# Transformer block: self-attention, convolutional cross-attention, quantised gated feed-forward

A Trainium2 kernel in raw Bass, and a series of changes to it. Each change is traced through the code, then its result is given.

The kernel splits fp32 data into fp16 high and low parts for TensorE, runs masked softmax attention over eight batches, then a 16-head causal convolution and a gated feed-forward whose weights are decoded from codes. For the convolution, `store_taps` and `load_toeplitz` pass the taps through the DRAM tensor `kscr` into Toeplitz blocks `T32`, while Vector (`m = 0`) and GpSimd (`m = 1`) form each head's pairwise products. Heads below `WIDE` keep fp32 products in `KV32`, a four-slot ring in `arena`; later heads go through the two-slot `kvp` and are split into the fp16 ring `KV`. `convolve` multiplies block by products on TensorE, and ScalarE's `conv_out` moves the result to `Ys`. Hand-placed semaphores order all of this: `s_kv` counts products, `s_y` finished convolutions, `s_ys` evacuations and `s_qkl` the query and key splits.

## The inputs

The reference program's inputs, by name, type and shape:

~~~text
x: float32 [8, 128, 256]
ctx_2048: float32 [8, 128, 256]
L0_attn_Wq: float32 [256, 256]
L0_attn_Wk: float32 [256, 256]
L0_attn_Wv: float32 [256, 256]
L0_attn_Wo: float32 [256, 256]
L0_xattn_ssm_kernel: float32 [16, 256]
L0_xattn_D: float32 [16]
L0_ffn_gate_W_packed: int32 [2048, 128]
L0_ffn_gate_scales: float32 [2048, 8]
L0_ffn_up_W_packed: int32 [2048, 128]
L0_ffn_up_scales: float32 [2048, 8]
L0_ffn_down_W_packed: int32 [256, 1024]
L0_ffn_down_scales: float32 [256, 64]
~~~

## The kernel

This version passes the check below. Parts that the changes do not touch are left out, as marked.

~~~python
from contextlib import ExitStack
import concourse.bass as bass
from concourse import mybir
F32, F16, BF16, I32 = mybir.dt.float32, mybir.dt.float16, mybir.dt.bfloat16, mybir.dt.int32
F8, U8 = mybir.dt.float8e4, mybir.dt.uint8
ACT = mybir.ActivationFunctionType
ALU = mybir.AluOpType
AX = mybir.AxisListType
P = 128
B = 8
D = 256
CHUNKS = D // P
H = 16
DH = D // H
HD = 8
NPAIR = 5
NUNIQ = 36
WIDE = 10
NSLOT = 8
DIAG = 11
YROW = 52
MLP = 2048
STEPS = MLP // D
UNITS = STEPS * 4
RW = 4
HALF = 512
EPS = 1e-5
SCALE = 1.0 / 128 ** 0.5
NEG = -1.0e30
W_GAIN = 16.0
MAX_GAIN = 8.0
DECODE_GAIN = 2.0 ** 6 * W_GAIN
UP_SCALE = 1.0 / W_GAIN
def build(nc, x_d, ctx_d, wqkv_d, wo_d, ker_d, skip_d, gu_scale_d, down_scale_d, codes_d, out_d):
    scr = nc.dram_tensor("qk_scratch", (2, 2, 2, DH, H, HALF), F16, kind="Internal").ap()
    kscr = nc.dram_tensor("kscr", (H, 384), F32, kind="Internal").ap()
    ctx = ExitStack()
    with ctx:
        def sb(name, shape, dt=F32):
            return ctx.enter_context(nc.sbuf_tensor(name, shape, dt))
        def sem(name):
            return ctx.enter_context(nc.semaphore(name))
        def view(ap, dims, offset=0):
            return bass.AP(ap.tensor, ap.offset + offset, [list(ap.ap[0])] + [list(d) for d in dims])
        X = sb("X", [P, B, D])
        XN = sb("XN", [P, B, D])
        xTh = sb("xTh", [P, CHUNKS, B * P], F16)
        xTl = sb("xTl", [P, CHUNKS, B * P], F16)
        w16 = sb("w16", [P, 2, CHUNKS, 3, D], F16)
        wqkvh, wqkvl = w16[:, 0], w16[:, 1]
        W32 = w16[:, :, :, :, :].rearrange("p a b c d -> p (a b c d)").bitcast(F32).rearrange("p (n w) -> p n w", n=2)
        wo = sb("wo", [P, CHUNKS, D])
        Ys = sb("Ys", [P, H, 2, B, YROW])
        arena = sb("arena", [P, 9728])
        kx = arena[:, 0:3072].rearrange("p (m b h i) -> p m b h i", m=2, b=B, h=H)
        KVR = 4
        KV = arena[:, 3072:5632].bitcast(F16).rearrange("p (r m s n) -> p r m s n", r=KVR, m=2, s=2)
        T = arena[:, 5632:9728].bitcast(F16).rearrange("p (h l s) -> p h l s", h=H, s=2)
        T32 = arena[:, 5632:9728].rearrange("p (h l) -> p h l", h=H)
        KV32 = arena[:, 3072:5632].rearrange("p (r m n) -> p r m n", r=KVR, m=2)
        KPR = 2
        kvp = sb("kvp", [P, KPR, 2, 320])
        taps = sb("taps", [H, 384])
        taps16 = sb("taps16", [H, 384, 2], F16)
        Z = arena[:, 0:4096].rearrange("p (r n) -> p r n", r=2)
        spare = XN[:, :, :].rearrange("p b d -> p (b d)")
        xh32 = xTh[:, :, :].rearrange("p c t -> p (c t)").bitcast(F32)
        xl32 = xTl[:, :, :].rearrange("p c t -> p (c t)").bitcast(F32)
        SOON = 2
        def codes(j):
            return (spare[:, 0:768] if j < SOON else arena[:, 5632 + 768 * (j % 2):6400 + 768 * (j % 2)]).bitcast(I32)
        def scales(j):
            return spare[:, 768:1536] if j < SOON else arena[:, 7168 + 768 * (j % 2):7936 + 768 * (j % 2)]
        def bits(j):
            return (xh32[:, 0:384] if j < SOON else arena[:, 8704:9088]).bitcast(I32)
        def bits2(j):
            return (xl32[:, 0:768] if j < SOON else arena[:, 4608:5376]).bitcast(I32)
        Wa = sb("Wa", [P, 4, 2, 768], F16)
        Wb = sb("Wb", [P, 4, 2, 768], F16)
        Wh = [Wa[:, 0], Wa[:, 1], Wb[:, 0], Wb[:, 1]]
        Wl = [Wa[:, 2], Wa[:, 3], Wb[:, 2], Wb[:, 3]]
        wqkv32 = Wb[:, :, :, :].rearrange("p a b c -> p (a b c)").bitcast(F32)[:, 0:1536].rearrange(
            "p (c w n) -> p c w n", c=CHUNKS, w=3)
        QK = sb("QK", [P, 2, 2, H // 2, HALF], F16)
        late = QK[:, 0].rearrange("p a b c -> p (a b c)").bitcast(F32)
        VR = 4
        val = late[:, 0:2048].rearrange("p (r t) -> p r t", r=VR)
        IR = 4
        ih = late[:, 2048:3072].bitcast(F16).rearrange("p (r t) -> p r t", r=IR)
        il = late[:, 3072:4096].bitcast(F16).rearrange("p (r t) -> p r t", r=IR)
        vaug = sb("vaug", [P, B, H, DH + 1])
        PR = 4
        PT = sb("PT", [P, PR, 4, P])
# ... lines 94 to 105 left out
        R = sb("R", [P, 2, 2 * H, HD])
# ... lines 107 to 126 left out
        psum = ctx.enter_context(nc.psum_tensor("bank", [P, 8, 512], F32))
# ... lines 128 to 180 left out
        CONV_EARLY = 8
        EARLY = 4
        DECODE_AHEAD = 7
        WARM = (13, 2, 1)
        ORDER = ([(j, n, g) for g in range(2) for j in range(EARLY) for n in range(2)]
                 + [(j, n, g) for j in range(EARLY, STEPS) for n in range(2) for g in range(2)])
        last_of = {j: u for u, (j, _, _) in enumerate(ORDER)}
        def late_decode(u, at):
            j, rest = divmod(u - at + DECODE_AHEAD, 4)
            return [j] if rest == 0 and EARLY <= j < STEPS else []
        def lo_done(u):
            return (s_ilv, u + 1) if u < 2 * EARLY - 1 else (s_il, u - 2 * EARLY + 2)
        def prod(h, m):
            return KV32[:, h % KVR, m, :] if h < WIDE else kvp[:, h % KPR, m, :]
        def conv_bank(h, lc):
            return bank[2 + (2 * h + lc) % 4] if h < CONV_EARLY else bank[6 + lc]
        def head_group(g):
            return g % 2, [4 * (g // 2) + j for j in range(4)]
        def load_codes(q, j):
            r = j % 2
            if j == 0:
                q.wait_ge(s_xt, 4)
            if j == SOON:
                for lc in range(2):
                    q.wait_ge(s_y[lc], H)
            before = j - 1 if j < SOON else j - 2
            if before >= 0:
                q.wait_ge(s_w32, 2 * (before + 1))
            q.dma_start(codes(j), codes_d[j]).then_inc(s_code[r], 16)
            q.dma_start(scales(j)[:, 0:512], bass.AP(
                gu_scale_d.tensor, gu_scale_d.offset + j * 8 * 512,
                [[512, 8], [0, 16], [1, 512]])).then_inc(s_code[r], 16)
            q.dma_start(scales(j)[:, 512:768], bass.AP(
                down_scale_d.tensor, down_scale_d.offset + j * 8 * D,
                [[D, 8], [0, 16], [1, D]])).then_inc(s_code[r], 16)
        @block.sync
        def _(sp):
            def load_x(pr, n):
                sp.dma_start(X[:, 2 * pr:2 * pr + 2 * n, :],
                             x_d[2 * pr:2 * pr + 2 * n].rearrange("b t d -> t b d")).then_inc(s_x[pr], 16)
            def load_w(w):
                sp.dma_start(wqkv32[:, :, w, :],
                             wqkv_d[w].rearrange("(c p) n -> p c n", p=P)).then_inc(s_w[w], 16)
            def load_ctx(m):
                sp.dma_start(kx[:, m], ctx_d[m]).then_inc(s_ctx[m], 16)
            def load_skip():
                sp.dma_start(taps[:, :], ker_d).then_inc(s_skip, 16)
                sp.dma_start(skip[:, :], bass.AP(skip_d.tensor, skip_d.offset,
                                                 [[1, H], [1, 1]])).then_inc(s_skip, 16)
            def store_taps():
                sp.wait_ge(s_tap, 3)
                sp.dma_start(kscr[WIDE:H], taps16[WIDE:H, :, :].rearrange("h l s -> h (l s)").bitcast(F32)).then_inc(s_kscr, 16)
                sp.dma_start(kscr[0:WIDE], taps[0:WIDE, :]).then_inc(s_kscr, 16)
            def load_toeplitz(g):
                sp.wait_ge(s_kscr, 32)
                sp.dma_start(T32[:, 8 * g:8 * g + 8, :],
                             bass.AP(kscr.tensor, kscr.offset + 1 + 8 * g * 384,
                                     [[1, P], [384, 8], [1, D]])).then_inc(s_toep[g], 16)
            def load_wo():
                sp.dma_start(wo[:, :, :], wo_d.rearrange("(c p) n -> p c n", p=P)).then_inc(s_w[3], 16)
            def fill_minus():
                sp.wait_ge(s_const, 2)
                for g in range(2):
                    for par in range(2):
                        sp.dma_start(QK[64 * par + 48:64 * par + 50, g, 1],
                                     view(minus, [[0, H // 2], [1, HALF]])).then_inc(s_minus, 16)
            def store_qk(g, k, m):
                sp.wait_ge(s_qkl, 4 * g + 2 * k + m + 1)
                for part in range(2):
                    sp.dma_start(scr[g, k, part, :, 8 * m:8 * m + 8],
                                 nat[g][k][:, m, part, :]).then_inc(s_scr[2 * g + k], 16)
            def pack_qk(g, k):
                sp.wait_ge(s_scr[2 * g + k], 64)
                for par in range(2):
                    for first, parts, row in ((0, 2, 0), (0, 1, 32)) if k == 0 else ((0, 1, 0), (0, 2, 16)):
                        src = scr[g, k, first:first + parts, :, par::2].rearrange("s d h t -> (s d) h t")
                        rows = 64 * par + row
                        sp.dma_start(QK[rows:rows + 16 * parts, g, k, :, :],
                                     src).then_inc(s_pack[g][k], 16)
            def max_rows(b):
                sp.wait_ge(s_mt, b + 1)
                for par in range(2):
                    rows = 64 * par + 48
                    sp.dma_start(QK[rows:rows + 2, b // 4, 0, :, P * (b % 4):P * (b % 4) + P],
                                 mT[H * par:H * par + H, b % 2, :]).then_inc(s_rows[b % 2], 16)
            def early_codes(j):
                load_codes(sp, j)
            load_x(0, 1)
            load_x(1, 1)
# ... lines 270 to 307 left out
            for b, n in ((0, 2), (2, 2), (4, 2), (6, 1)):
                sp.wait_ge(s_fin, b + n)
                sp.dma_start(out_d[b:b + n].rearrange("b t d -> t b d"), XN[:, b:b + n, :]).then_inc(s_out, 16)
            sp.wait_ge(s_out, 16 * 5)
        @block.gpsimd
        def _(pool):
            g_ = nc.gpsimd
            z = [0]
            def own(ins):
                z[0] += 1
                ins.then_inc(s_zero, 1)
                pool.wait_ge(s_zero, z[0])
            own(g_.memset(ident[:, :], 0.0))
            g_.affine_select(out=ident[:, :], in_=ident[:, :], compare_op=ALU.not_equal, fill=1.0, base=0,
# ... lines 322 to 325 left out
            def rstds(ln, n0, n):
                if ln == 0:
                    own(g_.tensor_scalar(veps[:, n0:n0 + n], mv[:, n0:n0 + n, 1], EPS, None, ALU.add))
                    g_.tensor_tensor(rstd[:, n0:n0 + n], veps[:, n0:n0 + n], nhalf[:, n0:n0 + n],
                                     ALU.pow).then_inc(s_rstd[ln], n)
                else:
                    own(g_.tensor_tensor(rstd[:, n0:n0 + n], veps[:, n0:n0 + n], nhalf[:, n0:n0 + n], ALU.pow))
                    g_.tensor_scalar(shift[:, n0:n0 + 1], mv[:, n0:n0 + 1, 0], rstd[:, n0:n0 + 1], -1.0,
                                     ALU.mult, ALU.mult).then_inc(s_rstd[ln], 1)
            def rstd_x(n0, n):
                pool.wait_ge(s_mv[0], n0 + n)
                rstds(0, n0, n)
            def make_ones():
                g_.memset(vaug[:, :, :, DH:DH + 1], 1.0).then_inc(s_const, 1)
# ... lines 340 to 344 left out
            for m, keep, base in ((above, ALU.is_ge, 0), (below, ALU.is_ge, -1)):
                sign = 1 if m is above else -1
                own(g_.memset(m[:, :], 0.0))
                for rows in half:
                    own(g_.affine_select(out=m[rows, :], in_=m[rows, :], compare_op=keep, fill=NEG, base=base,
                                         pattern=[[-sign, 65]], channel_multiplier=sign))
            own(g_.memset(identb[:, :], 0.0))
            g_.affine_select(out=identb[:, :], in_=identb[:, :], compare_op=ALU.not_equal, fill=1.0, base=0,
                             pattern=[[-1, P]], channel_multiplier=1).then_inc(s_const, 1)
            def products(h):
                m = 1
                if h >= KPR + WIDE:
                    pool.wait_ge(s_kvl[1], h - KPR - WIDE + 1)
                elif KVR <= h < WIDE:
                    pool.wait_ge(s_y[1], h - KVR + 1)
                a = kx[:, m, :, h, :]
                g_.tensor_tensor(
                    view(prod(h, m), [[40, B], [8, NPAIR], [1, HD]]),
                    view(a, [[12 * H, B], [0, NPAIR], [1, HD]]),
                    view(a, [[12 * H, B], [1, NPAIR], [1, HD]]), ALU.mult).then_inc(s_kv[1], 1)
            def kv_lo(h):
                pool.wait_ge(s_kvh, h - WIDE + 1)
                g_.tensor_tensor(KV[:, h % KVR, 1, 1, :], kvp[:, h % KPR, 1, :], KV[:, h % KVR, 1, 0, :],
                                 ALU.subtract).then_inc(s_kvl[1], 1)
            pool.wait_ge(s_ctx[1], 16)
            for h in range(KPR):
                products(h)
            own(g_.memset(later[:, :], 1.0))
            g_.affine_select(out=later[:, :], in_=later[:, :], compare_op=ALU.is_gt, fill=0.0, base=0,
                             pattern=[[-1, P]], channel_multiplier=1).then_inc(s_const, 1)
# ... lines 375 to 380 left out
            def max_pieces(b):
                r = b % 2
                pool.wait_ge(s_mhi, b + 1)
                hi = view(mp[:, r], [[16, 2], [4, 2], [1, 4]])
                lo = view(mp[:, r], [[16, 2], [4, 2], [1, 4]], 8)
                by_half = [[4, 2], [8, 2], [1, 4]]
                g_.tensor_tensor(lo, view(ms[:, r], by_half), hi, ALU.subtract).then_inc(s_mch, 1)
            def conv_products(b, lc):
                r = b % 2
                if lc == 0:
                    pool.wait_ge(s_qx, b + 1)
                    if b >= 2:
                        pool.wait_ge(s_r, 2 * (b - 1))
                if b == 0:
                    pool.wait_ge(s_wrap, 8)
                rows, convolved, q = 1024 * lc, YROW * (B * lc + b), 16 * H * lc
                every = [2 * B * YROW, H]
                g_.tensor_tensor(view(Z[:, r], [[64, H], [1, NPAIR], [NSLOT, HD]], rows),
                                 view(Ys[:, 0, 0], [every, [DIAG, NPAIR], [1, HD]], convolved),
                                 view(qx[:, r], [[16, H], [1, NPAIR], [1, HD]], q), ALU.mult).then_inc(s_z, 1)
                g_.tensor_tensor(view(Z[:, r], [[64, H], [1, 3], [NSLOT, HD]], rows + NPAIR),
                                 view(Ys[:, 0, 0], [every, [DIAG - 1, 3], [1, HD]], convolved + DIAG - 1),
                                 view(qx[:, r], [[16, H], [-1, 3], [1, HD]], q + 7), ALU.mult).then_inc(s_z, 1)
            def decode_scale(j, nib):
                if nib == 0:
                    pool.wait_ge(s_bits, 5 * j + 5)
                    pool.wait_ge(s_code[j % 2], 48 * (j // 2 + 1))
                    if j == 0:
                        pool.wait_ge(s_v, B)
                    else:
                        pool.wait_ge(s_ffl, j)
                g_.tensor_tensor(W32[:, nib, :], bits(j)[:, 192 * nib:192 * nib + 192].bitcast(F8),
                                 scales(j), ALU.mult).then_inc(s_w32, 1)
            def act_lo(u):
                pool.wait_ge(s_ih, u + 1)
                if u >= IR:
                    pool.wait_ge(s_down, u - IR + 1)
                g_.tensor_tensor(il[:, u % IR], val[:, u % VR], ih[:, u % IR], ALU.subtract).then_inc(s_il, 1)
            def rstd_cross(b):
                pool.wait_ge(s_veps[1], b + 1)
                rstds(1, b, 1)
            def rstd_ffn(b):
                pool.wait_ge(s_veps[2], b + 1)
                rstds(2, b, 1)
            products(2)
            products(3)
            products(4)
            products(5)
            products(6)
            products(7)
            products(8)
            products(9)
            products(10)
            products(11)
            kv_lo(10)
            products(12)
            max_pieces(0)
            kv_lo(11)
            products(13)
            max_pieces(1)
            decode_scale(0, 0)
            kv_lo(12)
            kv_lo(13)
            products(14)
            products(15)
            decode_scale(0, 1)
            max_pieces(2)
            kv_lo(14)
            kv_lo(15)
            max_pieces(3)
            max_pieces(4)
            decode_scale(1, 0)
            decode_scale(1, 1)
            max_pieces(5)
            rstd_cross(0)
            conv_products(0, 0)
            decode_scale(2, 0)
            decode_scale(2, 1)
            rstd_cross(1)
            conv_products(0, 1)
            rstd_cross(2)
# ... lines 462 to 498 left out
        def _(sc):
            s_ = nc.scalar
            def weight_hi(w):
                sc.wait_ge(s_w[w], 16)
                s_.activation(wqkvh[:, :, w, :], wqkv32[:, :, w, :], ACT.Copy).then_inc(s_wh, 1)
            def x_hi(pr):
                sc.wait_ge(s_xt, pr + 1)
                s_.activation(xTh[:, :, 256 * pr:256 * pr + 256].rearrange("p c (b t) -> p b c t", b=2),
                              bank[pr % 2][:, :].rearrange("p (b c t) -> p b c t", b=2, c=2),
                              ACT.Copy).then_inc(s_xth, 1)
            def q_hi(g, n):
                sc.wait_ge(s_qk, 4 * g + n + 1)
                s_.activation(nat[g][n // 2][:, n % 2, 0, :], bank[2 + n][:, :],
                              ACT.Copy).then_inc(s_qkh, 1)
            def v_out(b):
                sc.wait_ge(s_v, b + 1)
                s_.activation(vaug[:, b, :, 0:DH],
                              bank[6 + b % 2][:, 0:D].rearrange("p (h d) -> p h d", h=H),
                              ACT.Copy).then_inc(s_vs, 1)
            def kv_hi(h):
                for m in range(2):
                    sc.wait_ge(s_kv[m], h + 1)
                    if h >= KVR:
                        sc.wait_ge(s_y[m], h - KVR + 1)
                s_.activation(KV[:, h % KVR, :, 0, :], kvp[:, h % KPR, :, :], ACT.Copy).then_inc(s_kvh, 1)
            def conv_out(h, lc):
                sc.wait_ge(s_y[lc], h + 1)
                s_.activation(view(Ys[:, h, lc], [[YROW, B], [DIAG, NPAIR], [1, HD]]),
                              conv_bank(h, lc)[:, 0:320].rearrange("p (b d m) -> p b d m", b=B, d=NPAIR),
                              ACT.Copy).then_inc(s_ys[lc], 1)
            def wrap_round(g):
                for lc in range(2):
                    sc.wait_ge(s_ys[lc], 4 * g + 4)
                rows = Ys[:, 4 * g, 0]
                every = [YROW, 4 * 2 * B]
                s_.activation(view(rows, [every, [1, 4]], 4 * DIAG + 4), view(rows, [every, [1, 4]], 4 * DIAG),
                              ACT.Copy).then_inc(s_wrap, 1)
                s_.activation(view(rows, [every, [DIAG, 3], [1, 3]], HD),
                              view(rows, [every, [DIAG, 3], [1, 3]], DIAG + 5), ACT.Copy).then_inc(s_wrap, 1)
            def max_hi(b):
                sc.wait_ge(s_ms, b + 1)
                if b >= 2:
                    sc.wait_ge(s_mpt, b - 1)
                s_.activation(view(mp[:, b % 2], [[16, 2], [4, 2], [1, 4]]),
                              view(ms[:, b % 2], [[4, 2], [8, 2], [1, 4]]), ACT.Copy).then_inc(s_mhi, 1)
                exp_max(b)
            def exp_max(b):
                sc.wait_ge(s_ms, b + 1)
                if b >= 4:
                    sc.wait_ge(s_och, 4 * (b - 4) + 1)
                s_.activation(em[:, b % 4, :], ms[:, b % 2], ACT.Exp, scale=-SCALE * MAX_GAIN).then_inc(s_em, 1)
            def probs(b, p):
                n = 2 * b + p
                sc.wait_ge(s_stt, n + 1)
                if n >= 2:
                    sc.wait_ge(s_pv, 2 * (n - 1))
                s_.activation(PT[:, 2 * (n % 2):2 * (n % 2) + 2].rearrange("p g h t -> p g (h t)"), psum[:, 2:4, :],
                              ACT.Exp, scale=SCALE).then_inc(s_exp, 1)
            def pv_out(b):
                sc.wait_ge(s_pv, 4 * b + 4)
                if b >= 2:
                    sc.wait_ge(s_tok, b - 1)
                else:
                    sc.wait_ge(s_scr[3], 64)
                s_.activation(pvs[:, b % 2, :], bank[4 + b % 2][:, :], ACT.Copy).then_inc(s_pvs, 1)
# ... lines 564 to 573 left out
            def act_hi(u):
                sc.wait_ge(s_act, u + 1)
                if u >= IR:
                    sc.wait_ge(s_down, u - IR + 1)
                s_.activation(ih[:, u % IR], val[:, u % VR], ACT.Copy).then_inc(s_ih, 1)
# ... lines 579 to 587 left out
            def ln_eps(ln, b):
                sc.wait_ge(s_mv[ln], b + 1)
                s_.activation(veps[:, b:b + 1], mv[:, b, 1:2], ACT.Identity, bias=eps[:, 0:1]).then_inc(s_veps[ln], 1)
            def ln_apply(ln, b):
                sc.wait_ge(s_x1 if ln == 1 else s_x2, b + 1)
                sc.wait_ge(s_rstd[ln], b + 1)
                if ln == 1 and b == 0:
                    sc.wait_ge(s_w32, 2 * SOON)
                s_.activation(XN[:, b, :], X[:, b, :], ACT.Identity, bias=shift[:, b:b + 1],
                              scale=rstd[:, b:b + 1]).then_inc(s_xn[ln], 1)
            def take_heads(b):
                sc.wait_ge(s_ot, b + 1)
                if b >= 2:
                    sc.wait_ge(s_proj, b - 1)
                s_.activation(oT[:, b % 2], bank[7][:, 0:D].rearrange("p (c t) -> p c t", c=2),
                              ACT.Copy).then_inc(s_ott, 1)
            def take_out(b):
                sc.wait_ge(s_proj, b + 1)
                s_.activation(X[:, b, :], bank[7][:, 0:D], ACT.Copy).then_inc(s_x1, 1)
            def take_max(b):
                sc.wait_ge(s_mpt, b + 1)
                if b >= 2:
                    sc.wait_ge(s_rows[b % 2], 32 * (b // 2))
                s_.activation(mT[:, b % 2, :], bank[7][0:2 * H, 0:P],
                              ACT.Copy).then_inc(s_mt, 1)
            def take_query(b):
                sc.wait_ge(s_qt, b + 1)
                if b >= 2:
                    sc.wait_ge(s_z, 4 * (b - 2) + 4)
                s_.activation(view(qx[:, b % 2], [[16, 2 * H], [HD, 2], [1, HD]]),
                              view(bank[6][:, :], [[HD, 2 * H], [0, 2], [1, HD]]),
                              ACT.Copy).then_inc(s_qx, 1)
            def take_ffn(b):
                sc.wait_ge(s_yt, b + 1)
                s_.activation(xTh[:, :, P * b:P * b + P],
                              bank[7][:, 0:D].rearrange("p (c t) -> p c t", c=2),
                              ACT.Copy).then_inc(s_yth, 1)
            def decode_hi(j):
                w_hi_step(j)
# ... lines 627 to 653 left out
            conv_out(3, 0)
            conv_out(3, 1)
            wrap_round(0)
            conv_out(4, 0)
            conv_out(4, 1)
            v_out(6)
            conv_out(5, 0)
            v_out(7)
            conv_out(5, 1)
            conv_out(6, 0)
            conv_out(6, 1)
            conv_out(7, 0)
            kv_hi(10)
            conv_out(7, 1)
            wrap_round(1)
            max_hi(0)
            conv_out(8, 0)
            conv_out(8, 1)
            kv_hi(11)
            take_max(0)
            kv_hi(12)
            conv_out(9, 0)
            conv_out(9, 1)
            conv_out(10, 0)
            max_hi(1)
            conv_out(10, 1)
            conv_out(11, 0)
            conv_out(11, 1)
            wrap_round(2)
            kv_hi(13)
            take_max(1)
            probs(0, 0)
            conv_out(12, 0)
            conv_out(12, 1)
            probs(0, 1)
            max_hi(2)
            conv_out(13, 0)
            kv_hi(14)
            kv_hi(15)
            conv_out(13, 1)
            decode_hi(0)
            conv_out(14, 0)
            conv_out(14, 1)
            probs(1, 0)
            max_hi(3)
            conv_out(15, 0)
            conv_out(15, 1)
            wrap_round(3)
            probs(1, 1)
            take_max(2)
            pv_out(0)
# ... lines 705 to 823 left out
        def _(ve):
            v_ = nc.vector
            def ln_stats(ln, b):
                v_.bn_stats(out=stats[:, b, :], in_=X[:, b, :]).then_inc(s_st[ln], 1)
                ve.wait_ge(s_st[ln], b + 1)
                v_.bn_aggr(out=mv[:, b, :], in_=stats[:, b, :]).then_inc(s_mv[ln], 1)
            def stats_x(b):
                if b in (0, 2, 4):
                    ve.wait_ge(s_x[b // 2], 16)
                ln_stats(0, b)
            def apply_x(b):
                ln_apply(0, b, 2 * (b // 2) + 2 if b < 4 else B)
            def ln_apply(ln, b, n):
                ve.wait_ge(s_rstd[ln], n)
                v_.tensor_scalar(XN[:, b, :], X[:, b, :], mv[:, b, 0:1], rstd[:, b:b + 1],
                                 ALU.subtract, ALU.mult).then_inc(s_xn[ln], 1)
            def x_lo(pr):
                ve.wait_ge(s_xth, pr + 1)
                v_.tensor_tensor(xTl[:, :, 256 * pr:256 * pr + 256].rearrange("p c (b t) -> p b c t", b=2),
                                 bank[pr % 2][:, :].rearrange("p (b c t) -> p b c t", b=2, c=2),
                                 xTh[:, :, 256 * pr:256 * pr + 256].rearrange("p c (b t) -> p b c t", b=2),
                                 ALU.subtract).then_inc(s_xtl, 1)
            def weight_lo(w):
                ve.wait_ge(s_wh, w + 1)
                v_.tensor_tensor(wqkvl[:, :, w, :], wqkv32[:, :, w, :], wqkvh[:, :, w, :],
                                 ALU.subtract).then_inc(s_wl, 1)
            def q_lo(g, n):
                ve.wait_ge(s_qkh, 4 * g + n + 1)
                v_.tensor_tensor(nat[g][n // 2][:, n % 2, 1, :], bank[2 + n][:, :],
                                 nat[g][n // 2][:, n % 2, 0, :], ALU.subtract).then_inc(s_qkl, 1)
            def products(h):
                if h == 0:
                    ve.wait_ge(s_ctx[0], 16)
                if h >= KPR + WIDE:
                    ve.wait_ge(s_kvl[0], h - KPR - WIDE + 1)
                elif KVR <= h < WIDE:
                    for lc in range(2):
                        ve.wait_ge(s_y[lc], h - KVR + 1)
                a = kx[:, 0, :, h, :]
                v_.tensor_tensor(view(prod(h, 0), [[40, B], [8, NPAIR], [1, HD]]),
                                 view(a, [[12 * H, B], [0, NPAIR], [1, HD]]),
                                 view(a, [[12 * H, B], [1, NPAIR], [1, HD]]), ALU.mult).then_inc(s_kv[0], 1)
            def kv_lo(h):
                ve.wait_ge(s_kvh, h - WIDE + 1)
                v_.tensor_tensor(KV[:, h % KVR, 0, 1, :], kvp[:, h % KPR, 0, :], KV[:, h % KVR, 0, 0, :],
                                 ALU.subtract).then_inc(s_kvl[0], 1)
            def split_taps():
                ve.wait_ge(s_skip, 32)
                v_.tensor_tensor(taps[:, 128:129], taps[:, 128:129], skip[:, :], ALU.add).then_inc(s_tap, 1)
                ve.wait_ge(s_tap, 1)
                v_.tensor_copy(out=taps16[:, :, 0], in_=taps[:, :]).then_inc(s_tap, 1)
                ve.wait_ge(s_tap, 2)
                v_.tensor_tensor(taps16[:, :, 1], taps[:, :], taps16[:, :, 0], ALU.subtract).then_inc(s_tap, 1)
            def pair_max(b, p):
                n = 2 * b + p
                if p == 0 and b >= 2:
                    ve.wait_ge(s_mch, b - 1)
                ve.wait_ge(s_s, n + 1)
                v_.tensor_reduce(mx[:, b % 2, 8 * p:8 * p + 8],
                                 psum[:, 0:2, :].rearrange("p g (h t) -> p (g h) t", h=4),
                                 AX.X, ALU.max).then_inc(s_max, 1)
                if p == 1:
                    ve.wait_ge(s_max, n + 1)
                    if b == 0:
                        ve.wait_ge(s_const, 6)
                    if b >= 2:
                        ve.wait_ge(s_em, b - 1)
                    v_.tensor_scalar(ms[:, b % 2], mx[:, b % 2], guard[:, 0:1], 1.0 / MAX_GAIN,
                                     ALU.max, ALU.mult).then_inc(s_ms, 1)
# ... lines 893 to 929 left out
            def w_lo(j):
                ve.wait_ge(s_ffh, j + 1)
                v_.scalar_tensor_tensor(out=Wl[j % RW].rearrange("p a b -> p (a b)"),
                                        in0=W32[:, :, :].rearrange("p a b -> p (a b)"), scalar=DECODE_GAIN,
                                        in1=Wh[j % RW].rearrange("p a b -> p (a b)"),
                                        op0=ALU.mult, op1=ALU.subtract).then_inc(s_ffl, 1)
            def sum_slots(b, half):
                ve.wait_ge(s_z, 4 * b + 2 * half + 2)
                if half == 0 and b >= 2:
                    ve.wait_ge(s_rt, b - 1)
                v_.tensor_reduce(R[:, b % 2, H * half:H * half + H],
                                 view(Z[:, b % 2], [[NSLOT, H * HD], [1, NSLOT]], 1024 * half),
                                 AX.X, ALU.add).then_inc(s_r, 1)
            def gate_up(u):
                ve.wait_ge(s_gel, u + 1)
                ve.wait_ge(s_u, u + 1)
                v_.scalar_tensor_tensor(out=val[:, u % VR], in0=bank[2 * (u % 2) + 1][:, :], scalar=UP_SCALE,
                                        in1=val[:, u % VR], op0=ALU.mult, op1=ALU.mult).then_inc(s_act, 1)
            def act_lo(u):
                ve.wait_ge(s_ih, u + 1)
                if u >= IR:
                    ve.wait_ge(s_down, u - IR + 1)
                v_.tensor_tensor(il[:, u % IR], val[:, u % VR], ih[:, u % IR], ALU.subtract).then_inc(s_ilv, 1)
            def stats_ffn(b):
                ve.wait_ge(s_rt, b + 1)
                v_.tensor_tensor(X[:, b, :], X[:, b, :], bank[6][:, 0:D], ALU.add).then_inc(s_x2, 1)
                ve.wait_ge(s_x2, b + 1)
                ln_stats(2, b)
            def stats_cross(b):
                ve.wait_ge(s_x1, b + 1)
                ln_stats(1, b)
            def ffn_lo(b):
                ve.wait_ge(s_yth, b + 1)
                v_.tensor_tensor(xTl[:, :, P * b:P * b + P],
                                 bank[7][:, 0:D].rearrange("p (c t) -> p c t", c=2),
                                 xTh[:, :, P * b:P * b + P], ALU.subtract).then_inc(s_ytl, 1)
            def decode_codes(j):
                codes_split(j)
                codes_join(j)
# ... lines 969 to 1003 left out
            q_lo(1, 3)
            products(4)
            products(5)
            products(6)
            products(7)
            products(8)
            products(9)
            pair_max(0, 0)
            products(10)
            pair_max(0, 1)
            products(11)
            pair_max(1, 0)
            kv_lo(10)
            products(12)
            kv_lo(11)
            pair_max(1, 1)
            products(13)
            decode_codes(0)
            kv_lo(12)
            pair_max(2, 0)
            products(14)
            kv_lo(13)
            pair_max(2, 1)
            products(15)
            pair_max(3, 0)
            kv_lo(14)
            kv_lo(15)
            pair_max(3, 1)
            w_lo(0)
            pair_max(4, 0)
            decode_codes(1)
            pair_max(4, 1)
            normalise(0)
            pair_max(5, 0)
            normalise(1)
            pair_max(5, 1)
            stats_cross(0)
            decode_codes(2)
            w_lo(1)
# ... lines 1043 to 1118 left out
            v_.tensor_tensor(il[:, (UNITS - 1) % IR], val[:, (UNITS - 1) % VR], ih[:, (UNITS - 1) % IR],
                             ALU.subtract).then_inc(s_il_last, 1)
            for b in range(B):
                if b in (0, 4, 6):
# ... lines 1123 to 1127 left out
        def _(pe):
# ... lines 1129 to 1131 left out
            def keep_busy(n):
                for i in range(n):
                    mmul(bank[6 + i % 2][:, 256:256 + P], ident[:, :], ident[:, :], start=True, stop=True)
# ... lines 1135 to 1152 left out
            def project_qk(n, t0, t1):
                k, m = n // 2, n % 2
                return three(bank[2 + n][:, t0 % HALF:t0 % HALF + t1 - t0],
                             lambda c: wqkvh[:, c, k, P * m:P * m + P], lambda c: wqkvl[:, c, k, P * m:P * m + P],
                             lambda c: xTh[:, c, t0:t1], lambda c: xTl[:, c, t0:t1], range(2))
            def qk_pair(n, pr):
                if pr == 0:
# ... lines 1160 to 1163 left out
                    project_qk(n, 0, 256)
                else:
                    pe.wait_ge(s_xtl, 2)
                    project_qk(n, 256, 512).then_inc(s_qk, 1)
            def qk_half(n):
                pe.wait_ge(s_xtl, 4)
                pe.wait_ge(s_qkl, n + 1)
                project_qk(n, HALF, 2 * HALF).then_inc(s_qk, 1)
# ... lines 1172 to 1181 left out
            def take(n, last_reader, count):
                pe.wait_ge(*reader[n])
                reader[n] = (last_reader, count)
            def convolve(h, lc):
                if h == 0 and lc == 0:
                    pe.wait_ge(s_qkl, 8)
                if h >= CONV_EARLY:
                    take(6 + lc, s_ys[lc], h + 1)
                elif h >= 2:
                    pe.wait_ge(s_ys[lc], h - 1)
                out = view(conv_bank(h, lc)[:, 0:320], [[40, B], [1, NUNIQ]])
                def kv(m, r):
                    return view(KV[:, h % KVR, m, r, :], [[40, B], [1, NUNIQ]])
                def wide(m):
                    return view(prod(h, m), [[40, B], [1, NUNIQ]])
                if lc == 0 and h % 8 == 0:
                    pe.wait_ge(s_toep[h // 8], 16)
                if h < WIDE:
                    pe.wait_ge(s_kv[0], h + 1)
                    if lc == 0:
                        mmul(out, T32[:, h, 0:P], wide(0), start=True, stop=True).then_inc(s_y[0], 1)
                    else:
                        mmul(out, T32[:, h, P:2 * P], wide(0), start=True, stop=False)
                        pe.wait_ge(s_kv[1], h + 1)
                        mmul(out, T32[:, h, 0:P], wide(1), start=False, stop=True).then_inc(s_y[1], 1)
                    return
                pe.wait_ge(s_kvl[0], h - WIDE + 1)
                if lc == 0:
                    for n, (s, r) in enumerate(((0, 0), (1, 0), (0, 1))):
                        last = mmul(out, T[:, h, 0:P, s], kv(0, r), start=(n == 0), stop=(n == 2))
                    last.then_inc(s_y[0], 1)
                else:
                    for n, (s, r) in enumerate(((0, 0), (1, 0), (0, 1))):
                        mmul(out, T[:, h, P:2 * P, s], kv(0, r), start=(n == 0), stop=False)
                    pe.wait_ge(s_kvl[1], h - WIDE + 1)
                    for n, (s, r) in enumerate(((0, 0), (1, 0), (0, 1))):
                        last = mmul(out, T[:, h, 0:P, s], kv(1, r), start=False, stop=(n == 2))
                    last.then_inc(s_y[1], 1)
            half = [slice(0, 64), slice(64, P)]
            def fill_masked(banks, transposed):
                dark, first = (half[1], 0) if transposed else (half[0], 64)
                for par in range(2):
                    rows = half[par]
                    mmul(view(banks[par][dark, :], [[P, 4], [1, 64]], first), identb[rows, rows],
                         view(above[rows, :], [[0, 4], [0, 64]], 64), start=True, stop=True, skip_group_check=True)
# ... lines 1227 to 1256 left out
            def scores_t(b, p):
                n = 2 * b + p
                if n == 0:
                    for lc in range(2):
                        pe.wait_ge(s_ys[lc], CONV_EARLY)
                    pe.wait_ge(s_minus, 64)
                    fill_masked(bank[2:4], True)
# ... lines 1264 to 1279 left out
            def gate_and_up(u):
# ... lines 1281 to 1287 left out
                for w, (out, signal) in enumerate(((bank[2 * (u % 2)], s_g), (bank[2 * (u % 2) + 1], s_u))):
                    if u >= 2:
                        pe.wait_ge(s_gel if w == 0 else s_act, u - 1)
                    col = slice(256 * w + P * nib, 256 * w + P * nib + P)
                    three(out[:, :],
# ... lines 1293 to 1319 left out
            def row_scores(b, p):
                if p == 0 and b % 4 == 0:
                    for k in range(2):
                        pe.wait_ge(s_pack[b // 4][k], 64)
                scores(b, p)
            def key_scores(b, p):
                if p == 0:
                    pe.wait_ge(s_rows[b % 2], 32 * (b // 2 + 1))
                scores_t(b, p)
# ... lines 1329 to 1342 left out
            def turn_max(b):
                take(7, s_mt, b + 1)
                pe.wait_ge(s_mch, b + 1)
                mmul(bank[7][0:2 * H, 0:P], mp[:, b % 2, :], identh[:, :], start=True, stop=True).then_inc(s_mpt, 1)
            def turn_query(b):
                take(6, s_qx, b + 1)
                pe.wait_ge(s_xn[1], b + 1)
                for c in range(2):
                    last = t_.transpose(bank[6][:, P * c:P * c + P], XN[:, b, P * c:P * c + P], ident[:, :])
                last.then_inc(s_qt, 1)
# ... lines 1353 to 1370 left out
            def turn_ffn(b):
                take(7, s_ytl, b + 1)
                pe.wait_ge(s_xn[2], b + 1)
                for c in range(2):
                    last = t_.transpose(bank[7][:, P * c:P * c + P], XN[:, b, c::2], ident[:, :])
                last.then_inc(s_yt, 1)
# ... lines 1377 to 1571 left out
def kernel(x, ctx_2048, L0_attn_Wq, L0_attn_Wk, L0_attn_Wv, L0_attn_Wo, L0_xattn_ssm_kernel, L0_xattn_D,
# ... lines 1573 to 1577 left out
    def arr(a):
        return np.asarray(a)
    def regroup(a, axis):
        a = arr(a)
        a = np.moveaxis(a, axis, 0)
        a = a.reshape(2, 4, 2, DH, D).transpose(0, 2, 1, 3, 4).reshape(D, D)
        return np.moveaxis(a, 0, axis)
    keys = arr(ctx_2048).transpose(2, 0, 1).reshape(2, P, B, H, HD)[:, ::-1]
    keys = np.concatenate([keys, keys[..., :4]], axis=-1)
    def dims_first(a):
        return arr(a).reshape(D, 2, H // 2, DH).transpose(0, 1, 3, 2).reshape(D, D)
# ... lines 1589 to 1592 left out
    def by_step(rows):
        k = rows.shape[1]
        return rows.reshape(STEPS, P, 2, k).transpose(0, 3, 2, 1).reshape(STEPS, k, 2 * P)
# ... lines 1596 to 1604 left out
    for name, a in named:
        a = np.ascontiguousarray(a)
        arrays[f"in_{name}"] = a
        args.append(nc.dram_tensor(f"in_{name}", a.shape, mybir.dt.from_np(a.dtype), kind="ExternalInput").ap())
    out = nc.dram_tensor("out", (B, P, D), F32, kind="ExternalOutput").ap()
# ... lines 1610 to 1613 left out
~~~

## The check

Each version is built for the chip and then run in the instruction-level simulator with its race detector on. The run must end, and the outputs must be finite and agree with the reference within bounds. A version can fail by a data race (a PSUM bank conflict among them), a semaphore race, a deadlock, NaN or inf, wrong values, a read of memory that it has not written, or a refusal by the build. The simulator fills memory that was never written with NaN and refuses most reads of bytes that still belong to an earlier tile.

## Change 1, to the kernel above

~~~diff
--- before.py
+++ after.py
@@ -15,7 +15,7 @@
 HD = 8
 NPAIR = 5
 NUNIQ = 36
-WIDE = 10
+WIDE = 16
 NSLOT = 8
 DIAG = 11
 YROW = 52
@@ -57,7 +57,6 @@
         KV = arena[:, 3072:5632].bitcast(F16).rearrange("p (r m s n) -> p r m s n", r=KVR, m=2, s=2)
         T = arena[:, 5632:9728].bitcast(F16).rearrange("p (h l s) -> p h l s", h=H, s=2)
         T32 = arena[:, 5632:9728].rearrange("p (h l) -> p h l", h=H)
-        KV32 = arena[:, 3072:5632].rearrange("p (r m n) -> p r m n", r=KVR, m=2)
         KPR = 2
         kvp = sb("kvp", [P, KPR, 2, 320])
         taps = sb("taps", [H, 384])
@@ -190,8 +189,6 @@
             return [j] if rest == 0 and EARLY <= j < STEPS else []
         def lo_done(u):
             return (s_ilv, u + 1) if u < 2 * EARLY - 1 else (s_il, u - 2 * EARLY + 2)
-        def prod(h, m):
-            return KV32[:, h % KVR, m, :] if h < WIDE else kvp[:, h % KPR, m, :]
         def conv_bank(h, lc):
             return bank[2 + (2 * h + lc) % 4] if h < CONV_EARLY else bank[6 + lc]
         def head_group(g):
@@ -228,11 +225,10 @@
                 sp.dma_start(skip[:, :], bass.AP(skip_d.tensor, skip_d.offset,
                                                  [[1, H], [1, 1]])).then_inc(s_skip, 16)
             def store_taps():
-                sp.wait_ge(s_tap, 3)
-                sp.dma_start(kscr[WIDE:H], taps16[WIDE:H, :, :].rearrange("h l s -> h (l s)").bitcast(F32)).then_inc(s_kscr, 16)
-                sp.dma_start(kscr[0:WIDE], taps[0:WIDE, :]).then_inc(s_kscr, 16)
+                sp.wait_ge(s_tap, 1)
+                sp.dma_start(kscr, taps[:, :]).then_inc(s_kscr, 16)
             def load_toeplitz(g):
-                sp.wait_ge(s_kscr, 32)
+                sp.wait_ge(s_kscr, 16)
                 sp.dma_start(T32[:, 8 * g:8 * g + 8, :],
                              bass.AP(kscr.tensor, kscr.offset + 1 + 8 * g * 384,
                                      [[1, P], [384, 8], [1, D]])).then_inc(s_toep[g], 16)
@@ -355,11 +351,11 @@
                 m = 1
                 if h >= KPR + WIDE:
                     pool.wait_ge(s_kvl[1], h - KPR - WIDE + 1)
-                elif KVR <= h < WIDE:
-                    pool.wait_ge(s_y[1], h - KVR + 1)
+                elif h >= KPR:
+                    pool.wait_ge(s_y[1], h - KPR + 1)
                 a = kx[:, m, :, h, :]
                 g_.tensor_tensor(
-                    view(prod(h, m), [[40, B], [8, NPAIR], [1, HD]]),
+                    view(kvp[:, h % KPR, m, :], [[40, B], [8, NPAIR], [1, HD]]),
                     view(a, [[12 * H, B], [0, NPAIR], [1, HD]]),
                     view(a, [[12 * H, B], [1, NPAIR], [1, HD]]), ALU.mult).then_inc(s_kv[1], 1)
             def kv_lo(h):
@@ -432,21 +428,15 @@
             products(9)
             products(10)
             products(11)
-            kv_lo(10)
             products(12)
             max_pieces(0)
-            kv_lo(11)
             products(13)
             max_pieces(1)
             decode_scale(0, 0)
-            kv_lo(12)
-            kv_lo(13)
             products(14)
             products(15)
             decode_scale(0, 1)
             max_pieces(2)
-            kv_lo(14)
-            kv_lo(15)
             max_pieces(3)
             max_pieces(4)
             decode_scale(1, 0)
@@ -518,7 +508,7 @@
             def kv_hi(h):
                 for m in range(2):
                     sc.wait_ge(s_kv[m], h + 1)
-                    if h >= KVR:
+                    if h >= KVR + WIDE:
                         sc.wait_ge(s_y[m], h - KVR + 1)
                 s_.activation(KV[:, h % KVR, :, 0, :], kvp[:, h % KPR, :, :], ACT.Copy).then_inc(s_kvh, 1)
             def conv_out(h, lc):
@@ -663,15 +653,12 @@
             conv_out(6, 0)
             conv_out(6, 1)
             conv_out(7, 0)
-            kv_hi(10)
             conv_out(7, 1)
             wrap_round(1)
             max_hi(0)
             conv_out(8, 0)
             conv_out(8, 1)
-            kv_hi(11)
             take_max(0)
-            kv_hi(12)
             conv_out(9, 0)
             conv_out(9, 1)
             conv_out(10, 0)
@@ -680,7 +667,6 @@
             conv_out(11, 0)
             conv_out(11, 1)
             wrap_round(2)
-            kv_hi(13)
             take_max(1)
             probs(0, 0)
             conv_out(12, 0)
@@ -688,8 +674,6 @@
             probs(0, 1)
             max_hi(2)
             conv_out(13, 0)
-            kv_hi(14)
-            kv_hi(15)
             conv_out(13, 1)
             decode_hi(0)
             conv_out(14, 0)
@@ -856,11 +840,11 @@
                     ve.wait_ge(s_ctx[0], 16)
                 if h >= KPR + WIDE:
                     ve.wait_ge(s_kvl[0], h - KPR - WIDE + 1)
-                elif KVR <= h < WIDE:
+                elif h >= KPR:
                     for lc in range(2):
-                        ve.wait_ge(s_y[lc], h - KVR + 1)
+                        ve.wait_ge(s_y[lc], h - KPR + 1)
                 a = kx[:, 0, :, h, :]
-                v_.tensor_tensor(view(prod(h, 0), [[40, B], [8, NPAIR], [1, HD]]),
+                v_.tensor_tensor(view(kvp[:, h % KPR, 0, :], [[40, B], [8, NPAIR], [1, HD]]),
                                  view(a, [[12 * H, B], [0, NPAIR], [1, HD]]),
                                  view(a, [[12 * H, B], [1, NPAIR], [1, HD]]), ALU.mult).then_inc(s_kv[0], 1)
             def kv_lo(h):
@@ -870,10 +854,6 @@
             def split_taps():
                 ve.wait_ge(s_skip, 32)
                 v_.tensor_tensor(taps[:, 128:129], taps[:, 128:129], skip[:, :], ALU.add).then_inc(s_tap, 1)
-                ve.wait_ge(s_tap, 1)
-                v_.tensor_copy(out=taps16[:, :, 0], in_=taps[:, :]).then_inc(s_tap, 1)
-                ve.wait_ge(s_tap, 2)
-                v_.tensor_tensor(taps16[:, :, 1], taps[:, :], taps16[:, :, 0], ALU.subtract).then_inc(s_tap, 1)
             def pair_max(b, p):
                 n = 2 * b + p
                 if p == 0 and b >= 2:
@@ -1013,21 +993,15 @@
             pair_max(0, 1)
             products(11)
             pair_max(1, 0)
-            kv_lo(10)
             products(12)
-            kv_lo(11)
             pair_max(1, 1)
             products(13)
             decode_codes(0)
-            kv_lo(12)
             pair_max(2, 0)
             products(14)
-            kv_lo(13)
             pair_max(2, 1)
             products(15)
             pair_max(3, 0)
-            kv_lo(14)
-            kv_lo(15)
             pair_max(3, 1)
             w_lo(0)
             pair_max(4, 0)
@@ -1193,7 +1167,7 @@
                 def kv(m, r):
                     return view(KV[:, h % KVR, m, r, :], [[40, B], [1, NUNIQ]])
                 def wide(m):
-                    return view(prod(h, m), [[40, B], [1, NUNIQ]])
+                    return view(kvp[:, h % KPR, m, :], [[40, B], [1, NUNIQ]])
                 if lc == 0 and h % 8 == 0:
                     pe.wait_ge(s_toep[h // 8], 16)
                 if h < WIDE:
~~~

The change sets `WIDE` to 16, drops the fp16 split of taps and products, and keeps every head's products in the two-slot `kvp` ring behind `s_y` waits. Two things are to be checked: whether `load_toeplitz`, waiting for `s_kscr` at 16, reads complete fp32 taps, and whether each `convolve` that Vector's `products(h)` awaits can finish without work queued behind it on Vector, such as `q_lo`.

`split_taps` keeps one addition, into `taps[:, 128:129]`, which raises `s_tap` to 1. `store_taps` waits for that and sends all 16 rows of 384 fp32 taps in one DMA, adding 16 to `s_kscr`. `load_toeplitz` waits for the full 16, and its last column in a row is 1 + 127 + 255 = 383. The taps are complete.

Vector's `products(2)` now takes `elif h >= KPR` and waits for `s_y[0]` at 2 - 2 + 1 = 1. Vector's printed calls run `q_lo(1, 3)`, `products(4)` and on to `products(15)`, and `s_kv[0]` counts heads in order, so `products(2)` stands ahead of `q_lo(1, 3)`. The Trainium skill ("TensorE: Matmul & The Clock Gate") gives VectorE a strict FIFO.

The first count of `s_y[0]` comes from `convolve(0, 0)`, which begins with `pe.wait_ge(s_qkl, 8)`. The eight counts are the eight `q_lo(g, n)` calls, and `q_lo(1, 3)` is one. Vector waits for TensorE, TensorE for Vector, and GpSimd's `products(2)` waits for `s_y[1]` at 1 behind them. Nothing moves again.

Verdict: it deadlocks.

Result: the version deadlocked.

~~~text
DeadlockException: Deadlock detected!
simulate(): machine quiescent with 26 timeline(s) still parked — deadlock:
  core 0 I-1224: parked on SemWait { wait: SyncWait { sync_type: semaphore, id: 155, ant_name: Some("s_y0"), wait_mode: sem_ge_imm, wait_value: Some(1), wait_reg: None }, receive_overhead_ns: 11 }
  core 0 I-1940: parked on SemWait { wait: SyncWait { sync_type: semaphore, id: 137, ant_name: Some("s_qkl"), wait_mode: sem_ge_imm, wait_value: Some(8), wait_reg: None }, receive_overhead_ns: 12 }
  core 0 I-253: parked on SemWait { wait: SyncWait { sync_type: semaphore, id: 156, ant_name: Some("s_y1"), wait_mode: sem_ge_imm, wait_value: Some(1), wait_reg: None }, receive_overhead_ns: 35 }
[cut]
~~~

## Change 2, to the kernel above

This one passes the check and is taken as given; a later change starts from it.

~~~diff
--- before.py
+++ after.py
@@ -15,7 +15,7 @@
 HD = 8
 NPAIR = 5
 NUNIQ = 36
-WIDE = 10
+WIDE = 16
 NSLOT = 8
 DIAG = 11
 YROW = 52
@@ -228,11 +228,10 @@
                 sp.dma_start(skip[:, :], bass.AP(skip_d.tensor, skip_d.offset,
                                                  [[1, H], [1, 1]])).then_inc(s_skip, 16)
             def store_taps():
-                sp.wait_ge(s_tap, 3)
-                sp.dma_start(kscr[WIDE:H], taps16[WIDE:H, :, :].rearrange("h l s -> h (l s)").bitcast(F32)).then_inc(s_kscr, 16)
-                sp.dma_start(kscr[0:WIDE], taps[0:WIDE, :]).then_inc(s_kscr, 16)
+                sp.wait_ge(s_tap, 1)
+                sp.dma_start(kscr, taps[:, :]).then_inc(s_kscr, 16)
             def load_toeplitz(g):
-                sp.wait_ge(s_kscr, 32)
+                sp.wait_ge(s_kscr, 16)
                 sp.dma_start(T32[:, 8 * g:8 * g + 8, :],
                              bass.AP(kscr.tensor, kscr.offset + 1 + 8 * g * 384,
                                      [[1, P], [384, 8], [1, D]])).then_inc(s_toep[g], 16)
@@ -432,21 +431,15 @@
             products(9)
             products(10)
             products(11)
-            kv_lo(10)
             products(12)
             max_pieces(0)
-            kv_lo(11)
             products(13)
             max_pieces(1)
             decode_scale(0, 0)
-            kv_lo(12)
-            kv_lo(13)
             products(14)
             products(15)
             decode_scale(0, 1)
             max_pieces(2)
-            kv_lo(14)
-            kv_lo(15)
             max_pieces(3)
             max_pieces(4)
             decode_scale(1, 0)
@@ -518,7 +511,7 @@
             def kv_hi(h):
                 for m in range(2):
                     sc.wait_ge(s_kv[m], h + 1)
-                    if h >= KVR:
+                    if h >= KVR + WIDE:
                         sc.wait_ge(s_y[m], h - KVR + 1)
                 s_.activation(KV[:, h % KVR, :, 0, :], kvp[:, h % KPR, :, :], ACT.Copy).then_inc(s_kvh, 1)
             def conv_out(h, lc):
@@ -663,15 +656,12 @@
             conv_out(6, 0)
             conv_out(6, 1)
             conv_out(7, 0)
-            kv_hi(10)
             conv_out(7, 1)
             wrap_round(1)
             max_hi(0)
             conv_out(8, 0)
             conv_out(8, 1)
-            kv_hi(11)
             take_max(0)
-            kv_hi(12)
             conv_out(9, 0)
             conv_out(9, 1)
             conv_out(10, 0)
@@ -680,7 +670,6 @@
             conv_out(11, 0)
             conv_out(11, 1)
             wrap_round(2)
-            kv_hi(13)
             take_max(1)
             probs(0, 0)
             conv_out(12, 0)
@@ -688,8 +677,6 @@
             probs(0, 1)
             max_hi(2)
             conv_out(13, 0)
-            kv_hi(14)
-            kv_hi(15)
             conv_out(13, 1)
             decode_hi(0)
             conv_out(14, 0)
@@ -870,10 +857,6 @@
             def split_taps():
                 ve.wait_ge(s_skip, 32)
                 v_.tensor_tensor(taps[:, 128:129], taps[:, 128:129], skip[:, :], ALU.add).then_inc(s_tap, 1)
-                ve.wait_ge(s_tap, 1)
-                v_.tensor_copy(out=taps16[:, :, 0], in_=taps[:, :]).then_inc(s_tap, 1)
-                ve.wait_ge(s_tap, 2)
-                v_.tensor_tensor(taps16[:, :, 1], taps[:, :], taps16[:, :, 0], ALU.subtract).then_inc(s_tap, 1)
             def pair_max(b, p):
                 n = 2 * b + p
                 if p == 0 and b >= 2:
@@ -1013,21 +996,15 @@
             pair_max(0, 1)
             products(11)
             pair_max(1, 0)
-            kv_lo(10)
             products(12)
-            kv_lo(11)
             pair_max(1, 1)
             products(13)
             decode_codes(0)
-            kv_lo(12)
             pair_max(2, 0)
             products(14)
-            kv_lo(13)
             pair_max(2, 1)
             products(15)
             pair_max(3, 0)
-            kv_lo(14)
-            kv_lo(15)
             pair_max(3, 1)
             w_lo(0)
             pair_max(4, 0)
~~~

## Change 3, to the kernel above

~~~diff
--- before.py
+++ after.py
@@ -355,11 +355,11 @@
                 m = 1
                 if h >= KPR + WIDE:
                     pool.wait_ge(s_kvl[1], h - KPR - WIDE + 1)
-                elif KVR <= h < WIDE:
-                    pool.wait_ge(s_y[1], h - KVR + 1)
+                elif h >= KPR:
+                    pool.wait_ge(s_y[1], h - KPR + 1)
                 a = kx[:, m, :, h, :]
                 g_.tensor_tensor(
-                    view(prod(h, m), [[40, B], [8, NPAIR], [1, HD]]),
+                    view(kvp[:, h % KPR, m, :], [[40, B], [8, NPAIR], [1, HD]]),
                     view(a, [[12 * H, B], [0, NPAIR], [1, HD]]),
                     view(a, [[12 * H, B], [1, NPAIR], [1, HD]]), ALU.mult).then_inc(s_kv[1], 1)
             def kv_lo(h):
~~~

The change makes GpSimd's `products` write every head's `m = 1` products into `kvp` and wait on `s_y[1]` for heads 2 to 11. Two things are to be checked: whether the buffer that `wide(1)` reads for `h < WIDE` is the one GpSimd's `products` wrote, and whether each `s_y[1]` count GpSimd awaits can be reached without work queued behind that wait on GpSimd.

GpSimd's `products(h)` now writes `kvp[:, h % KPR, 1, :]` for every head. `wide(1)` still reads `prod(h, 1)`, which for `h < WIDE`, heads 0 to 9, is `KV32[:, h % KVR, 1, :]`, a view of `arena`. Vector's `products` fills only the `m = 0` half of each slot. `convolve(0, 1)` waits for `s_kv[1]` at 1, and GpSimd's `products(0)` raises it after writing the other buffer. The second matmul then reads slot 0, `m = 1`, which starts at column 3072 + 320 = 3392 of `arena`. The other printed writes of those columns, `kv_hi` and `kv_lo` from head 10 and `Z` after `s_wrap` at 8, come only after head 0's convolution. The count is met, yet the bytes behind it were never written.

GpSimd's `products(2)` waits for `s_y[1]` at 1, raised by `convolve(0, 1)`. For these heads the only GpSimd count inside `convolve` is `s_kv[1]` at `h + 1`, and `products(0)` stands ahead of the wait. Vector's first `s_y` wait, in `products(4)`, follows `q_lo(1, 3)`. So TensorE gets to head 0 and its matmul reads unwritten `arena`.

Verdict: it reads memory that it has not written, or goes out of bounds.

Result: the version read memory that it had not written, or went out of bounds.

~~~text
RuntimeError: Attempt to read data for sbuf tensor arena (id: 13) accessed memory that's uninitialized
~~~

## Change 4, on top of change 2

~~~diff
--- before.py
+++ after.py
@@ -511,7 +511,7 @@
             def kv_hi(h):
                 for m in range(2):
                     sc.wait_ge(s_kv[m], h + 1)
-                    if h >= KVR + WIDE:
+                    if h >= KVR:
                         sc.wait_ge(s_y[m], h - KVR + 1)
                 s_.activation(KV[:, h % KVR, :, 0, :], kvp[:, h % KPR, :, :], ACT.Copy).then_inc(s_kvh, 1)
             def conv_out(h, lc):
@@ -843,11 +843,11 @@
                     ve.wait_ge(s_ctx[0], 16)
                 if h >= KPR + WIDE:
                     ve.wait_ge(s_kvl[0], h - KPR - WIDE + 1)
-                elif KVR <= h < WIDE:
+                elif h >= KPR:
                     for lc in range(2):
-                        ve.wait_ge(s_y[lc], h - KVR + 1)
+                        ve.wait_ge(s_y[lc], h - KPR + 1)
                 a = kx[:, 0, :, h, :]
-                v_.tensor_tensor(view(prod(h, 0), [[40, B], [8, NPAIR], [1, HD]]),
+                v_.tensor_tensor(view(kvp[:, h % KPR, 0, :], [[40, B], [8, NPAIR], [1, HD]]),
                                  view(a, [[12 * H, B], [0, NPAIR], [1, HD]]),
                                  view(a, [[12 * H, B], [1, NPAIR], [1, HD]]), ALU.mult).then_inc(s_kv[0], 1)
             def kv_lo(h):
@@ -1170,7 +1170,7 @@
                 def kv(m, r):
                     return view(KV[:, h % KVR, m, r, :], [[40, B], [1, NUNIQ]])
                 def wide(m):
-                    return view(prod(h, m), [[40, B], [1, NUNIQ]])
+                    return view(kvp[:, h % KPR, m, :], [[40, B], [1, NUNIQ]])
                 if lc == 0 and h % 8 == 0:
                     pe.wait_ge(s_toep[h // 8], 16)
                 if h < WIDE:
~~~

The change moves Vector's `m = 0` products and the `wide` reads to the two-slot `kvp` ring, waits on `s_y` from head `KPR`, and restores `kv_hi`'s earlier threshold. Two things are to be checked: whether GpSimd's `m = 1` products are in `kvp` when `wide(1)` reads it, and whether each `convolve` that Vector's `products(h)` awaits can finish without later Vector work, such as `q_lo`.

GpSimd's `products(h)` still writes `prod(h, 1)`, which with `WIDE = 16` is `KV32[:, h % KVR, 1, :]` for every head. `wide(1)` now reads `kvp[:, h % KPR, 1, :]`, and Vector writes only `kvp[:, h % KPR, 0, :]`. `convolve(0, 1)` would therefore read a half of `kvp` that nobody fills. It stands behind `convolve(0, 0)` on TensorE, so whether it is reached depends on the second place.

Vector's `products(2)` takes `elif h >= KPR` and waits for `s_y[0]` at 2 - 2 + 1 = 1. From `q_lo(1, 3)` on, Vector's printed calls start at `products(4)` and count up to `products(15)`, so `products(2)` is ahead of `q_lo(1, 3)` on an in-order queue. The first `s_y[0]` count comes from `convolve(0, 0)`, whose first line is a wait for `s_qkl` at 8. That count takes all eight `q_lo(g, n)` calls, `q_lo(1, 3)` among them.

Vector needs TensorE's first convolution, and TensorE needs a split queued behind Vector's wait. GpSimd joins them at `products(4)`, awaiting `s_y[1]` at 1. The circle closes before any `wide` read.

Verdict: it deadlocks.

Result: the version deadlocked.

~~~text
DeadlockException: Deadlock detected!
simulate(): machine quiescent with 26 timeline(s) still parked — deadlock:
  core 0 I-1222: parked on SemWait { wait: SyncWait { sync_type: semaphore, id: 155, ant_name: Some("s_y0"), wait_mode: sem_ge_imm, wait_value: Some(1), wait_reg: None }, receive_overhead_ns: 11 }
  core 0 I-1938: parked on SemWait { wait: SyncWait { sync_type: semaphore, id: 137, ant_name: Some("s_qkl"), wait_mode: sem_ge_imm, wait_value: Some(8), wait_reg: None }, receive_overhead_ns: 12 }
  core 0 I-255: parked on SemWait { wait: SyncWait { sync_type: semaphore, id: 156, ant_name: Some("s_y1"), wait_mode: sem_ge_imm, wait_value: Some(1), wait_reg: None }, receive_overhead_ns: 35 }
[cut]
~~~
